# A change to a kernel

A Trainium2 kernel in Tile for eight cores. Each change is traced through the code before it is run; then its result is given, and at the end why.

## The inputs

From the reference program:

~~~python
kernel_name = 'mk_xattn_ffn_d2_seqx_r2_778531'
~~~

The reference program's inputs, by name, type and shape, before any split over the cores:

~~~text
x: bfloat16 [8, 512, 512]
ctx_768: bfloat16 [8, 512, 384]
L0_xattn_Wv: bfloat16 [256, 512]
L0_xattn_bv: bfloat16 [256]
L0_xattn_Wt: bfloat16 [256, 384]
L0_xattn_bt: bfloat16 [256]
L0_ffn_w1: bfloat16 [2048, 512]
L0_ffn_conv_w: bfloat16 [2048, 1, 3]
L0_ffn_conv_b: bfloat16 [2048]
L0_ffn_w2: bfloat16 [512, 2048]
L1_xattn_w_q: bfloat16 [512, 512]
L1_xattn_b_q: bfloat16 [512]
L1_xattn_w_k: bfloat16 [384, 512]
L1_xattn_b_k: bfloat16 [512]
L1_xattn_w_v: bfloat16 [384, 512]
L1_xattn_b_v: bfloat16 [512]
L1_xattn_w_o: bfloat16 [512, 512]
L1_xattn_b_o: bfloat16 [512]
L1_ffn_W_r: bfloat16 [512, 512]
L1_ffn_W_k: bfloat16 [512, 512]
L1_ffn_W_v: bfloat16 [512, 512]
L1_ffn_mu_r: bfloat16 [512]
L1_ffn_mu_k: bfloat16 [512]
~~~

## The kernel

This version passes the check below.

~~~python
from contextlib import ExitStack
from concourse import mybir
from concourse.masks import make_identity
F32 = mybir.dt.float32
BF16 = mybir.dt.bfloat16
U16 = mybir.dt.uint16
FP16 = mybir.dt.float16
ALU = mybir.AluOpType
ACT = mybir.ActivationFunctionType
AX = mybir.AxisListType
P = 128
GROUPS = [list(range(8))]
MAGIC = 12582912.0
EIGHT = ("core_a", "core_b", "hbm")
def input_shard_spec():
    return {
        "x": (EIGHT, None, None),
        "ctx_768": (EIGHT, None, None),
        "L0_ffn_w1": (EIGHT, None),
        "L0_ffn_w2": (None, EIGHT),
        "L1_ffn_W_r": (EIGHT, None),
        "L1_ffn_W_k": (EIGHT, None),
        "L1_ffn_W_v": (EIGHT, None),
    }
def kernel(tc, ins, outs):
    nc = tc.nc
    V, S, G, T = nc.vector, nc.scalar, nc.gpsimd, nc.tensor
    out = outs[0]
    with (
        tc.sbuf_pool(name="const", bufs=1) as cp,
        tc.sbuf_pool(name="work", bufs=2) as wp,
        tc.psum_pool(name="ps", bufs=1) as pp,
        ExitStack() as stack,
    ):
        def c(name, shape, dt=BF16):
            return cp.tile(shape, dt, name=name, tag=name)
        def w(name, shape, dt=BF16, bufs=2):
            return wp.tile(shape, dt, name=name, tag=name, bufs=bufs)
        def ca(name, shape, tag, dt=BF16):
            return cp.tile(shape, dt, name=name, tag=tag)
        def f512(name="f512"):
            return wp.tile([P, 512], F32, name=name, tag="f512", bufs=6)
        def one(shape, dt=F32):
            return pp.tile(shape, dt, name="one", tag="one", bufs=8)
        def send(cc, k, dst, src):
            return cc.remote_dma_broadcast_einops(dst, src, remote_sem=cc.sems[k], repeat="R p f -> S p R f")
        x_sb = ca("x_sb", [P, 4, 512], "x_sb")
        xr_ = ins["x"][0].rearrange("(i p) d -> p i d", p=P)
        nc.sync.dma_start(out=x_sb[:, 0:2, :], in_=xr_[:, 0:2, :])
        ctx = c("ctx", [P, 4, 384])
        nc.scalar.dma_start(out=ctx[:], in_=ins["ctx_768"][0].rearrange("(i p) d -> p i d", p=P))
        nc.sync.dma_start(out=x_sb[:, 2:4, :], in_=xr_[:, 2:4, :])
        Wt = c("Wt", [P, 2, 384])
        nc.scalar.dma_start(out=Wt[:], in_=ins["L0_xattn_Wt"][:, :].rearrange("(a p) d -> p a d", p=P))
        Wv = ca("Wv", [P, 2, 512], "Wv")
        nc.sync.dma_start(out=Wv[:], in_=ins["L0_xattn_Wv"][:, :].rearrange("(a p) d -> p a d", p=P))
        pro = ca("pro", [P, 4, 1024], "pro")
        w1s = pro[:, 0].rearrange("p (a d) -> p a d", a=2)
        nc.scalar.dma_start(out=w1s, in_=ins["L0_ffn_w1"][:, :].rearrange("(a p) d -> p a d", p=P))
        w2s = pro[:, 1].rearrange("p (a d) -> p a d", a=4)
        nc.sync.dma_start(out=w2s, in_=ins["L0_ffn_w2"][:, :].rearrange("(a p) h -> p a h", p=P))
        vecs0 = c("vecs0", [4, P])
        nc.gpsimd.dma_start(out=vecs0[0:2, :], in_=ins["L0_xattn_bv"][:].rearrange("(a p) -> a p", p=P))
        nc.gpsimd.dma_start(out=vecs0[2:4, :], in_=ins["L0_xattn_bt"][:].rearrange("(a p) -> a p", p=P))
        wrk = c("wrk", [P, 512])
        nc.scalar.dma_start(out=wrk[0:64, :], in_=ins["L1_ffn_W_r"][:, :])
        nc.sync.dma_start(out=wrk[64:128, :], in_=ins["L1_ffn_W_k"][:, :])
        wvv = c("wvv", [64, 512])
        nc.sync.dma_start(out=wvv[:], in_=ins["L1_ffn_W_v"][:, :])
        cw = c("cw", [16, 384])
        nc.sync.dma_start(out=cw[:], in_=ins["L0_ffn_conv_w"][:, :, :].rearrange("(a p) o j -> a (p o j)", p=P))
        wk = c("wk", [P, 3, 512])
        nc.sync.dma_start(out=wk[:], in_=ins["L1_xattn_w_k"][:, :].rearrange("(a p) d -> p a d", p=P))
        wvx = c("wvx", [P, 3, 512])
        nc.sync.dma_start(out=wvx[:], in_=ins["L1_xattn_w_v"][:, :].rearrange("(a p) d -> p a d", p=P))
        NV = 36
        vo = {}
        vecs = c("vecs", [NV, P])
        r0 = 0
        for nm, n in (("L0_ffn_conv_b", 16), ("L1_xattn_b_k", 4), ("L1_xattn_b_q", 4),
                      ("L1_xattn_b_v", 4), ("L1_ffn_mu_r", 4), ("L1_ffn_mu_k", 4)):
            nc.sync.dma_start(out=vecs[r0:r0 + n, :], in_=ins[nm][:].rearrange("(a p) -> a p", p=P))
            vo[nm] = r0
            r0 += n
        wq = c("wq", [P, 4, 512])
        nc.sync.dma_start(out=wq[:], in_=ins["L1_xattn_w_q"][:, :].rearrange("(a p) d -> p a d", p=P))
        wo = c("wo", [P, 4, 512])
        nc.sync.dma_start(out=wo[:], in_=ins["L1_xattn_w_o"][:, :].rearrange("(a p) d -> p a d", p=P))
        bo = c("bo", [P, 512])
        nc.sync.dma_start(out=bo[:], in_=ins["L1_xattn_b_o"][:].unsqueeze(0).to_broadcast([P, 512]))
        ident = c("ident", [P, P])
        make_identity(nc, ident[:])
        onesf = c("onesf", [P, P], F32)
        V.memset(onesf[:], 1.0)
        ones = c("ones", [P, P])
        V.memset(ones[:], 1.0)
        pick = c("pick", [P, 4, 32])
        G.memset(pick[:], 0.0)
        for g in range(4):
            G.memset(pick[:, g, :].rearrange("p (a b) -> p a b", b=4)[:, :, g:g + 1], 1.0)
        nhalf = c("nhalf", [P, 4], F32)
        G.memset(nhalf[:], -0.5)
        x3T = c("x3T", [P, 4, 514])
        G.memset(x3T[:, :, 0:2], 0.0)
        hsb = [ca(f"hs{k}", [P, 2, 514], f"hs{k}") for k in range(2)]
        for k in range(2):
            G.memset(hsb[k][:, :, 0:1], 0.0)
            G.memset(hsb[k][:, :, 513:514], 0.0)
        def col(nm, i):
            return vcol[:, vo[nm] + i:vo[nm] + i + 1]
        w12T = cp.tile([P, 16, 1024], BF16, name="w12T", tag="w12T")
        w1T = w12T[:, 0:8, :]
        w2T = w12T[:, 8:16, :]
        wffT = c("wffT", [P, 8, 768])
        totg = c("totg", [16, 8, 2], F32)
        wcc = stack.enter_context(tc.collective(replica_groups=GROUPS, shared_outs=[totg[:], w1T, w2T, wffT[:]], sems=4))
        def ev(eng, dst, src):
            if eng is S:
                S.copy(out=dst, in_=src)
            else:
                V.tensor_copy(dst, src)
        def normed(srcs):
            n = len(srcs)
            mv = w("mv", [P, 2, 2], F32, 6)
            for k, s in enumerate(srcs):
                st = w("bnst", [P, 6], F32, 4)
                V.bn_stats(out=st[:], in_=s)
                V.bn_aggr(out=mv[:, k, :], in_=st[:])
            rstd = w("rstd", [P, 2, 2], F32, 6)
            G.tensor_scalar(out=rstd[:, 1, 0:n], in0=mv[:, 0:n, 1], scalar1=1e-5, scalar2=None, op0=ALU.add)
            G.tensor_tensor(out=rstd[:, 0, 0:n], in0=rstd[:, 1, 0:n], in1=nhalf[:, 0:n], op=ALU.pow)
            xns = []
            for k, s in enumerate(srcs):
                xn = w("xn", [P, 512], BF16, 4)
                V.tensor_scalar(out=xn[:], in0=s, scalar1=mv[:, k, 0:1], scalar2=rstd[:, 0, k:k + 1], op0=ALU.subtract, op1=ALU.mult)
                xns.append(xn)
            return xns
        def flip(dst, srcs, nk, eng):
            n = len(srcs)
            ps = one([P, nk, n, P], BF16)
            for i, s in enumerate(srcs):
                for kt in range(nk):
                    T.transpose(ps[:, kt, i, :], s[:, kt * P:(kt + 1) * P], ident[:])
            ev(eng, dst, ps[:].rearrange("p k n f -> p k (n f)"))
        ctxT = c("ctxT", [P, 3, 512])
        xT = ca("xT", [P, 4, 512], "xT")
        WtT = ca("WtT", [P, 3, 256], "WtT")
        WvT = ca("WvT", [P, 4, 256], "WvT")
        pabs = c("pabs", [P, 2], F32)
        xn01 = normed([x_sb[:, i, :] for i in (0, 1)])
        xn23 = normed([x_sb[:, i, :] for i in (2, 3)])
        for k in range(2):
            junk = w("ta", [P, 1024], BF16, 3)
            S.activation(junk[:], pro[:, k], ACT.Abs, accum_out=pabs[:, k:k + 1])
        flip(ctxT[:, :, 0:256], [ctx[:, i, :] for i in (0, 1)], 3, V)
        flip(xT[:, :, 0:256], xn01, 4, S)
        flip(ctxT[:, :, 256:512], [ctx[:, i, :] for i in (2, 3)], 3, V)
        vps = one([P, 4], BF16)
        T.transpose(vps[:], vecs0[:], ident[0:4, 0:4])
        bvt = c("bvt", [P, 4], F32)
        V.tensor_copy(bvt[:], vps[:])
        flip(WtT[:], [Wt[:, a, :] for a in range(2)], 3, V)
        flip(xT[:, :, 256:512], xn23, 4, S)
        flip(WvT[:], [Wv[:, a, :] for a in range(2)], 4, V)
        ps = one([P, 2])
        T.matmul(ps[0:16, :], lhsT=onesf[:, 0:16], rhs=pabs[:], start=True, stop=True)
        tot = c("tot", [16, 2], F32)
        V.tensor_copy(tot[:], ps[0:16, :])
        inc0 = send(wcc, 3, totg[:], tot[:])
        wcc.wait_inc(wcc.sems[3], inc0, acquire=[totg[:]])
        w1raw = pro[:, 2]
        w2raw = pro[:, 3]
        ps = one([P, 4, 2, P], BF16)
        for kt in range(4):
            for a in range(2):
                T.transpose(ps[:, kt, a, :], w1s[:, a, kt * P:(kt + 1) * P], ident[:])
        S.copy(out=w1raw, in_=ps[:].rearrange("p k a f -> p (k a f)"))
        def project(dst, b0, wT, src, nk):
            y2 = w("ta", [P, 2, 512], BF16, 3)
            for m in range(2):
                ps = one([P, 512])
                for kt in range(nk):
                    T.matmul(ps[:], lhsT=wT[:, kt, m * P:(m + 1) * P], rhs=src[:, kt, :], start=kt == 0, stop=kt == nk - 1)
                bias = bvt[:, b0 + m:b0 + m + 1]
                V.tensor_scalar(out=dst[:, m, :], in0=ps[:], scalar1=bias, scalar2=None, op0=ALU.add)
                S.activation(y2[:, m, :], ps[:], ACT.Square, bias=bias)
            return y2
        def inv_norm(nm, y2):
            ps = one([P, 4])
            for i in range(4):
                for m in range(2):
                    T.matmul(ps[:, i:i + 1], lhsT=y2[:, m, i * P:(i + 1) * P], rhs=ones[:, 0:1], start=m == 0, stop=m == 1)
            ss = c(nm + "s", [P, 4], F32)
            V.tensor_scalar(out=ss[:], in0=ps[:], scalar1=1e-30, scalar2=None, op0=ALU.max)
            r = c(nm + "r", [P, 4], F32)
            G.tensor_tensor(out=r[:], in0=ss[:], in1=nhalf[:], op=ALU.pow)
            return ss, r
        tT = c("tT", [P, 2, 512])
        vT = c("vT", [P, 2, 512])
        t2 = project(tT, 2, WtT, ctxT, 3)
        v2 = project(vT, 0, WvT, xT, 4)
        ts_, rt = inv_norm("t", t2)
        vs_, rv = inv_norm("v", v2)
        rtp = one([P, 512])
        for i in range(4):
            dg = w("dgf", [P, P], F32, 4)
            V.tensor_scalar(out=dg[:], in0=ident[:], scalar1=rt[:, i:i + 1], scalar2=None, op0=ALU.mult)
            T.matmul(rtp[:, i * P:(i + 1) * P], lhsT=onesf[:], rhs=dg[:], start=True, stop=True)
        rts_ = ca("rts", [P, 512], "Wv", F32)
        S.copy(out=rts_[:], in_=rtp[:])
        si = c("si", [P, 4], F32)
        V.scalar_tensor_tensor(out=si[:], in0=vs_[:], scalar=1e8, in1=rv[:], op0=ALU.mult, op1=ALU.mult)
        tsum = c("tsum", [1, 2], F32)
        V.tensor_reduce(out=tsum[:], in_=totg[0:1].rearrange("p r f -> p f r"), axis=AX.X, op=ALU.add)
        ps = one([P, 2])
        T.matmul(ps[:], lhsT=onesf[0:1, :], rhs=tsum[:], start=True, stop=True)
        th = c("th", [P, 2], F32)
        V.tensor_scalar(out=th[:], in0=ps[:], scalar1=0.5 / (2048 * 512), scalar2=0.5e-5, op0=ALU.mult, op1=ALU.max)
        nth = c("nth", [P, 2], F32)
        V.tensor_scalar(out=nth[:], in0=th[:], scalar1=-1.0, scalar2=None, op0=ALU.mult)
        mean = c("mean", [P, 2], F32)
        V.tensor_scalar(out=mean[:], in0=th[:], scalar1=2.0, scalar2=None, op0=ALU.mult)
        def ternary(k, flat):
            ta = w("ta", [P, 1024], BF16, 3)
            tb = w("ta", [P, 1024], BF16, 3)
            V.tensor_scalar(out=ta[:], in0=flat, scalar1=th[:, k:k + 1], scalar2=None, op0=ALU.is_gt)
            V.tensor_scalar(out=tb[:], in0=flat, scalar1=nth[:, k:k + 1], scalar2=None, op0=ALU.is_lt)
            t = pro[:, k]
            V.tensor_tensor(out=t, in0=ta[:], in1=tb[:], op=ALU.subtract)
            return t
        inc1 = send(wcc, 0, w1T, ternary(0, w1raw))
        x1 = c("x1", [P, 4, 512], F32)
        xqT = ca("xqT", [P, 4, 512], "xqT")
        sm = c("sm", [P, 4, 8], F32)
        psds = []
        for i in range(4):
            ps = one([P, 512])
            for m in range(2):
                T.matmul(ps[:], lhsT=vT[:, m, i * P:(i + 1) * P], rhs=tT[:, m, :], start=m == 0, stop=m == 1)
            psds.append(ps)
        ps = one([P, NV], BF16)
        T.transpose(ps[:], vecs[:], ident[0:NV, 0:NV])
        vcol = c("vcol", [P, NV], F32)
        V.tensor_copy(vcol[:], ps[:])
        ps = one([P, 3, 16], BF16)
        for j in range(3):
            T.transpose(ps[:, j, :], cw[:].rearrange("a (p j) -> a p j", j=3)[:, :, j], ident[0:16, 0:16])
        cwc = c("cwc", [P, 16, 3])
        V.tensor_copy(cwc[:], ps[:].rearrange("p j m -> p m j"))
        kT = c("kT", [P, 4, 512])
        vat = c("vat", [P, 4, 512])
        def key_value(i):
            ps = one([P, 512])
            for kt in range(3):
                T.matmul(ps[:], lhsT=wk[:, kt, i * P:(i + 1) * P], rhs=ctxT[:, kt, :], start=kt == 0, stop=kt == 2)
            S.activation(kT[:, i, :], ps[:], ACT.Identity, bias=col("L1_xattn_b_k", i))
            ps = one([P, 512])
            for kt in range(3):
                T.matmul(ps[:], lhsT=ctxT[:, kt, i * P:(i + 1) * P], rhs=wvx[:, kt, :], start=kt == 0, stop=kt == 2)
            S.copy(out=vat[:, i, :], in_=ps[:])
        ds = []
        for i in range(4):
            A = f512()
            V.scalar_tensor_tensor(out=A[:], in0=rts_[:], scalar=si[:, i:i + 1], in1=psds[i][:], op0=ALU.min, op1=ALU.mult)
            V.scalar_tensor_tensor(out=x1[:, i, :], in0=A[:], scalar=rv[:, i:i + 1], in1=x_sb[:, i, :], op0=ALU.mult, op1=ALU.add, accum_out=sm[:, i, 0:1])
            V.tensor_scalar(out=sm[:, i, 1:2], in0=sm[:, i, 0:1], scalar1=-1.0 / 512, scalar2=None, op0=ALU.mult)
            d = f512()
            ds.append(d)
            S.activation(d[:], x1[:, i, :], ACT.Identity, bias=sm[:, i, 1:2])
            jk = w("jk", [P, 512])
            S.activation(jk[:], d[:], ACT.Square, accum_out=sm[:, i, 2:3])
            key_value(i)
            if i % 2 == 1:
                pr = slice(i - 1, i + 1)
                G.tensor_scalar(out=sm[:, pr, 3], in0=sm[:, pr, 2], scalar1=1.0 / 512, scalar2=1e-5, op0=ALU.mult, op1=ALU.add)
                G.tensor_tensor(out=sm[:, pr, 3], in0=sm[:, pr, 3], in1=nhalf[:, 0:2], op=ALU.pow)
        for pr in range(2):
            tl = (pr * 2, pr * 2 + 1)
            lo, hi = tl[0], tl[1] + 1
            for i in tl:
                V.tensor_reduce(out=sm[:, i, 4:5], in_=ds[i][:], axis=AX.X, op=ALU.max, apply_absolute_value=True)
            r_ = sm[:, lo:hi, 3]
            V.tensor_tensor(out=sm[:, lo:hi, 5], in0=sm[:, lo:hi, 4], in1=r_, op=ALU.mult)
            V.tensor_scalar(out=sm[:, lo:hi, 5], in0=sm[:, lo:hi, 5], scalar1=1e-5, scalar2=1.0 / 127.0, op0=ALU.max, op1=ALU.mult)
            V.reciprocal(out=sm[:, lo:hi, 6], in_=sm[:, lo:hi, 5])
            V.tensor_tensor(out=sm[:, lo:hi, 7], in0=sm[:, lo:hi, 6], in1=r_, op=ALU.mult)
            xqs = []
            for i in tl:
                d = ds[i]
                V.tensor_scalar(out=d[:], in0=d[:], scalar1=sm[:, i, 7:8], scalar2=MAGIC, op0=ALU.mult, op1=ALU.add)
                xq = w("xn", [P, 512], BF16, 4)
                V.tensor_scalar(out=xq[:], in0=d[:], scalar1=MAGIC, scalar2=sm[:, i, 5:6], op0=ALU.subtract, op1=ALU.mult)
                xqs.append(xq)
            flip(xqT[:, :, lo * P:hi * P], xqs, 4, S)
        ps = one([P, 2, 4, P], BF16)
        for hh in range(2):
            for a in range(4):
                T.transpose(ps[:, hh, a, :], w2s[:, a, hh * P:(hh + 1) * P], ident[:])
        S.copy(out=w2raw, in_=ps[:].rearrange("p k a f -> p (k a f)"))
        inc2 = send(wcc, 1, w2T, ternary(1, w2raw))
        cws = c("cws", [P, 16, 3], F32)
        V.tensor_scalar(out=cws[:], in0=cwc[:], scalar1=mean[:, 0:1], scalar2=None, op0=ALU.mult)
        PEC = (0, 3, 5, 6, 7)
        diag = ca("diag", [P, 2 * len(PEC), 3, P], "diag")
        for k, mp in enumerate(PEC):
            m = mp * 2
            G.tensor_tensor(out=diag[:, 2 * k:2 * k + 2], in0=ident[:].unsqueeze(1).unsqueeze(1).to_broadcast([P, 2, 3, P]),
                            in1=cwc[:, m:m + 2, :].unsqueeze(3).to_broadcast([P, 2, 3, P]), op=ALU.mult)
        wcc.wait_inc(wcc.sems[0], inc1, acquire=[w1T])
        hsil = ca("hsil", [P, 16, 512], "hsil")
        hmax = c("hmax", [P, 2, 512])
        def silu_max(mp, a, src, **kw):
            m = mp * 2 + a
            S.activation(hsil[:, m, :], src, ACT.Silu, **kw)
            single = mp >= 6
            if not single and a == 0:
                return
            lo = m if single else m - 1
            n = m + 1 - lo
            ab = hmax if mp == 0 else w("ta", [P, 2, 512], BF16, 3)
            V.tensor_scalar(out=ab[:, 0:n].bitcast(U16), in0=hsil[:, lo:m + 1, :].bitcast(U16), scalar1=0x7FFF, scalar2=None, op0=ALU.bitwise_and)
            if mp > 0:
                V.tensor_tensor(out=hmax[:, 0:n], in0=hmax[:, 0:n], in1=ab[:, 0:n], op=ALU.max)
            if mp == 5:
                V.tensor_tensor(out=hmax[:, 0, :], in0=hmax[:, 0, :], in1=hmax[:, 1, :], op=ALU.max)
        for mp in range(8):
            ps = []
            for a in range(2):
                ps.append(one([P, 512]))
                for kt in range(4):
                    T.matmul(ps[a][:], lhsT=w1T[:, mp, kt * 256 + a * P:kt * 256 + (a + 1) * P], rhs=xqT[:, kt, :], start=kt == 0, stop=kt == 3)
            if mp in PEC:
                k = PEC.index(mp)
                hs = hsb[k % 2]
                for a in range(2):
                    S.activation(hs[:, a, 1:513], ps[a][:], ACT.Identity, scale=mean[:, 0:1])
                for a in range(2):
                    pc = one([P, 512])
                    for j in range(3):
                        T.matmul(pc[:], lhsT=diag[:, 2 * k + a, j, :], rhs=hs[:, a, j:j + 512], start=j == 0, stop=j == 2)
                    silu_max(mp, a, pc[:], bias=col("L0_ffn_conv_b", mp * 2 + a))
            else:
                ys = []
                for a in range(2):
                    m = mp * 2 + a
                    y = f512()
                    S.activation(y[:], ps[a][:], ACT.Identity, scale=cws[:, m, 1:2], bias=col("L0_ffn_conv_b", m))
                    V.scalar_tensor_tensor(out=y[:, 1:512], in0=ps[a][:, 0:511], scalar=cws[:, m, 0:1], in1=y[:, 1:512], op0=ALU.mult, op1=ALU.add)
                    V.scalar_tensor_tensor(out=y[:, 0:511], in0=ps[a][:, 1:512], scalar=cws[:, m, 2:3], in1=y[:, 0:511], op0=ALU.mult, op1=ALU.add)
                    ys.append(y)
                for a in range(2):
                    silu_max(mp, a, ys[a][:])
        wffr = c("wffr", [P, 4, 192])
        ps = one([P, 4, 256], BF16)
        for kt in range(4):
            T.transpose(ps[:, kt, 0:P], wrk[:, kt * P:(kt + 1) * P], ident[:])
            T.transpose(ps[:, kt, P:P + 64], wvv[:, kt * P:(kt + 1) * P], ident[0:64, 0:64])
        S.copy(out=wffr[:, :, 0:P], in_=ps[:, :, 0:P])
        S.activation(wffr[:, :, P:192], ps[:, :, P:192], ACT.Copy, scale=0.5)
        inc3 = send(wcc, 2, wffT[:], wffr[:].rearrange("p a d -> p (a d)"))
        wcc.wait_inc(wcc.sems[1], inc2, acquire=[w2T])
        wcc.wait_inc(wcc.sems[2], inc3, acquire=[wffT[:]])
        stack.close()
        wf = wffT[:].rearrange("p r (k q f) -> p r k q f", k=4, q=3)
        wkf = c("wkf", [P, 4, 512])
        for kt in range(4):
            G.tensor_copy(wkf[:, kt, :].rearrange("p (r f) -> p r f", r=8), wf[:, :, kt, 1, :])
        ps = one([P, 4, P], BF16)
        for i in range(4):
            T.transpose(ps[:, i, :], hmax[:, 0, i * P:(i + 1) * P], ident[:])
        hm = w("hm", [P, 4], F32)
        V.tensor_reduce(out=hm[:], in_=ps[:], axis=AX.X, op=ALU.max)
        V.tensor_scalar(out=hm[:], in0=hm[:], scalar1=1e-5, scalar2=1.0 / 127.0, op0=ALU.max, op1=ALU.mult)
        hscb = w("hscb", [P, 4])
        with nc.allow_low_precision("scale row is applied in bf16 and inverted from the same value"):
            V.reciprocal(out=hscb[:], in_=hm[:])
        ps = one([P, 512])
        for i in range(4):
            dg = w("dg", [P, P], BF16, 4)
            V.tensor_scalar(out=dg[:], in0=ident[:], scalar1=hscb[:, i:i + 1], scalar2=None, op0=ALU.mult)
            T.matmul(ps[:, i * P:(i + 1) * P], lhsT=ones[:], rhs=dg[:], start=True, stop=True)
        hrow = c("hrow", [P, 512])
        S.copy(out=hrow[:], in_=ps[:])
        hinv = w("hinv", [P, 4], F32)
        V.reciprocal(out=hinv[:], in_=hscb[:])
        V.tensor_scalar(out=hinv[:], in0=hinv[:], scalar1=mean[:, 1:2], scalar2=None, op0=ALU.mult)
        hq = hsil
        for m in range(16):
            h16 = w("h16", [P, 512], FP16)
            V.tensor_tensor(out=h16[:], in0=hsil[:, m, :], in1=hrow[:], op=ALU.mult)
            V.tensor_scalar(out=hq[:, m, :], in0=h16[:], scalar1=MAGIC, scalar2=MAGIC, op0=ALU.add, op1=ALU.subtract)
        bvb = ca("bvb", [P, 6, P], "WtT")
        for g in range(4):
            G.tensor_copy(bvb[:, g, :], col("L1_xattn_b_v", g).to_broadcast([P, P]))
        ps = one([P, 512])
        for g in range(4):
            T.matmul(ps[:], lhsT=bvb[:, g, :], rhs=wo[:, g, :], start=g == 0, stop=g == 3)
        bof = ca("bof", [P, 512], "WvT", F32)
        V.tensor_tensor(out=bof[:], in0=ps[:], in1=bo[:], op=ALU.add)
        x2b = ca("x2b", [P, 4, 512], "pro", F32)
        x2T = ca("x2T", [P, 4, 512], "xT")
        qT = ca("qT", [P, 4, 512], "xqT")
        oT = ca("oT", [P, 4, 512], "x_sb")
        sc = 1.0 / float(32.0 ** 0.5)
        def down(ch):
            pd = [one([P, 512]) for _ in range(2)]
            def part(lo, hi):
                for m in range(lo, hi):
                    for ii in range(2):
                        i = ch * 2 + ii
                        T.matmul(pd[ii][:], lhsT=hq[:, m, i * P:(i + 1) * P], rhs=w2T[:, m // 2, (m % 2) * 512:(m % 2 + 1) * 512], start=m == 0, stop=m == 15)
            return pd, part
        def stages_q(ch, pd, ae):
            cs = slice(ch * 256, ch * 256 + 256)
            tl = (ch * 2, ch * 2 + 1)
            st = {}
            def s0():
                for ii, i in enumerate(tl):
                    V.scalar_tensor_tensor(out=x1[:, i, :], in0=pd[ii][:], scalar=hinv[:, i:i + 1], in1=x1[:, i, :], op0=ALU.mult, op1=ALU.add)
                st["xn"] = normed([x1[:, i, :] for i in tl])
            def s1():
                flip(x2T[:, :, cs], st["xn"], 4, ae)
                for i in tl:
                    G.tensor_tensor(out=x2b[:, i, :], in0=x1[:, i, :], in1=bof[:], op=ALU.add)
            def s2(mm):
                ps = one([P, 2, 256])
                for a in range(2):
                    for kt in range(4):
                        T.matmul(ps[:, a, :], lhsT=wq[:, kt, (mm * 2 + a) * P:(mm * 2 + a + 1) * P], rhs=x2T[:, kt, cs], start=kt == 0, stop=kt == 3)
                for a in range(2):
                    if ae is S and a == 0:
                        S.activation(qT[:, mm * 2 + a, cs], ps[:, a, :], ACT.Identity, bias=col("L1_xattn_b_q", mm * 2 + a))
                    else:
                        V.tensor_scalar(out=qT[:, mm * 2 + a, cs], in0=ps[:, a, :], scalar1=col("L1_xattn_b_q", mm * 2 + a), scalar2=None, op0=ALU.add)
            return [s0, s1, lambda: s2(0), lambda: s2(1)]
        difs = [ca(f"dif{k}", [P, 1028], f"hs{k}") for k in range(2)]
        ous = ca("ous", [P, 30 * 64], "diag", F32)
        def attention(t0, n, fill, pooled):
            cs = slice(t0, t0 + n)
            nb = 512 // n
            sets = [(g, kp) for g in range(4) for kp in range(4 // nb)]
            def scores(s):
                g, kp = sets[s]
                pss = [one([P, nb, n]) for _ in range(4)]
                for b in range(nb):
                    kt = kp * nb + b
                    for j in range(4):
                        T.matmul(pss[j][:, b, :], lhsT=kT[j * 32:(j + 1) * 32, g, kt * P:(kt + 1) * P], rhs=qT[j * 32:(j + 1) * 32, g, cs], start=True, stop=True)
                return pss
            if pooled:
                psum = one([P, n])
                oU = []
            nxt = scores(0)
            for s, (g, kp) in enumerate(sets):
                if kp == 0:
                    po = one([P, 2, 256])
                    last = {}
                    pts = {}
                for j in range(4):
                    pt = w("pt", [P, nb, n], BF16, 14)
                    S.activation(pt[:], nxt[j][:], ACT.Exp, scale=sc)
                    for b in range(nb):
                        pts[kp * nb + b, j] = pt[:, b, :]
                if s + 1 < len(sets):
                    nxt = scores(s + 1)
                for b in range(nb):
                    kt = kp * nb + b
                    for j in range(4):
                        hd = (g * 4 + j) * 32
                        last[j] = T.matmul(po[j * 32:(j + 1) * 32, 0, 0:n], lhsT=vat[:, kt, hd:hd + 32], rhs=pts[kt, j], start=kt == 0, stop=kt == 3)
                if pooled:
                    for b in range(nb):
                        kt = kp * nb + b
                        for j in range(4):
                            T.matmul(psum[j * 32:(j + 1) * 32, :], lhsT=pick[:, g, :], rhs=pts[kt, j], start=g == 0 and kt == 0, stop=g == 3 and kt == 3)
                    if kp == 4 // nb - 1:
                        u = ous[:, t0 * 4 + g * n:t0 * 4 + (g + 1) * n]
                        S.copy(out=u, in_=po[:, 0, 0:n])
                        oU.append(u)
                elif kp == 4 // nb - 1:
                    for kt in range(4):
                        for j in range(4):
                            mm = T.matmul(po[j * 32:(j + 1) * 32, 1, 0:n], lhsT=ones[:, 0:32], rhs=pts[kt, j], start=kt == 0, stop=kt == 3)
                            if kt == 0:
                                tc.add_manual_dep(mm.ins, last[j].ins.name, mybir.DependencyInfo(mybir.DependencyClass.NoSync, mybir.DependencyReason.DATA), reason="one accumulation group at a time in a bank")
                    rs_ = w("rs", [P, 256], F32)
                    V.reciprocal(out=rs_[:, 0:n], in_=po[:, 1, 0:n])
                    V.tensor_tensor(out=oT[:, g, cs], in0=po[:, 0, 0:n], in1=rs_[:, 0:n], op=ALU.mult)
                if fill:
                    fill.pop(0)()
            if pooled:
                rc = w("rs", [P, 256], F32)
                V.reciprocal(out=rc[:, 0:n], in_=psum[:])
                for g in range(4):
                    rb = w("rb", [P, 256], F32)
                    V.stream_shuffle(out=rb[:, 0:n], in_=rc[:, 0:n], mask=[g] * 32)
                    V.tensor_tensor(out=oT[:, g, cs], in0=oU[g], in1=rb[:, 0:n], op=ALU.mult)
        x3 = x1
        late = ca("late", [P, 16, 512], "hsil")
        xrT, xkT, kact = (late[:, 4 * k:4 * k + 4, :] for k in range(3))
        fin = late[:, 12:16, :].rearrange("p i d -> p (i d)")
        allf = cp.tile([P, 16384], BF16, name="allf", tag="w12T")
        def stages_tail(t0, n, hot):
            cs = slice(t0, t0 + n)
            tl = range(t0 // P, (t0 + n) // P)
            cur, prev = x3T[:, :, 2 + t0:2 + t0 + n], x3T[:, :, 1 + t0:1 + t0 + n]
            st = {}
            def s0():
                pss = []
                for i in tl:
                    ps = one([P, 512])
                    for g in range(4):
                        T.matmul(ps[:], lhsT=oT[:, g, i * P:(i + 1) * P], rhs=wo[:, g, :], start=g == 0, stop=g == 3)
                    pss.append(ps)
                for i, ps in zip(tl, pss):
                    V.tensor_tensor(out=x3[:, i, :], in0=ps[:], in1=x2b[:, i, :], op=ALU.add)
                st["xn"] = normed([x3[:, i, :] for i in tl])
            def s1():
                flip(cur, st["xn"], 4, S)
                dif = difs[0 if hot and t0 == 384 else 1 if hot else 0][:, 0:4 * n].rearrange("p (k f) -> p k f", k=4)
                (V if hot else G).tensor_tensor(out=dif, in0=cur, in1=prev, op=ALU.subtract)
                for kt in range(4):
                    V.scalar_tensor_tensor(out=xkT[:, kt, cs], in0=dif[:, kt, :], scalar=col("L1_ffn_mu_k", kt), in1=prev[:, kt, :], op0=ALU.mult, op1=ALU.add)
                if hot:
                    for kt in range(4):
                        V.scalar_tensor_tensor(out=xrT[:, kt, cs], in0=dif[:, kt, :], scalar=col("L1_ffn_mu_r", kt), in1=prev[:, kt, :], op0=ALU.mult, op1=ALU.add)
                else:
                    G.tensor_tensor(out=dif, in0=dif, in1=vcol[:, vo["L1_ffn_mu_r"]:vo["L1_ffn_mu_r"] + 4].unsqueeze(2).to_broadcast([P, 4, n]), op=ALU.mult)
                    G.tensor_tensor(out=xrT[:, :, cs], in0=dif, in1=prev, op=ALU.add)
            mb = 512 // n
            def s2():
                for mm in range(4 // mb):
                    ps = one([P, mb, n])
                    for a in range(mb):
                        for kt in range(4):
                            T.matmul(ps[:, a, :], lhsT=wkf[:, kt, (mm * mb + a) * P:(mm * mb + a + 1) * P], rhs=xkT[:, kt, cs], start=kt == 0, stop=kt == 3)
                    kr = w("kr", [P, mb, n])
                    if hot:
                        S.activation(kr[:], ps[:], ACT.Relu)
                    else:
                        V.tensor_scalar(out=kr[:], in0=ps[:], scalar1=0.0, scalar2=None, op0=ALU.max)
                    (V if hot else G).tensor_tensor(out=kact[:, mm * mb:(mm + 1) * mb, cs], in0=kr[:], in1=kr[:], op=ALU.mult)
            def s3():
                st["r"] = []
                for i in tl:
                    ps = one([P, 512])
                    for kt in range(4):
                        T.matmul(ps[:], lhsT=xrT[:, kt, i * P:(i + 1) * P], rhs=wf[:, :, kt, 0, :], start=kt == 0, stop=kt == 3)
                    rt_ = f512()
                    S.activation(rt_[:], ps[:], ACT.Tanh, scale=0.5)
                    st["r"].append(rt_)
            def s4():
                for i, rt_ in zip(tl, st["r"]):
                    ps = one([P, 512])
                    for kt in range(4):
                        T.matmul(ps[:], lhsT=kact[:, kt, i * P:(i + 1) * P], rhs=wf[:, :, kt, 2, :], start=kt == 0, stop=kt == 3)
                    V.scalar_tensor_tensor(out=rt_[:], in0=rt_[:], scalar=1.0, in1=ps[:], op0=ALU.add, op1=ALU.mult)
                    (V if hot else G).tensor_tensor(out=fin[:, i * 512:(i + 1) * 512], in0=rt_[:], in1=x3[:, i, :], op=ALU.add)
            return [s0, s1, s2, s3, s4]
        chunks = ((0, 256), (256, 128), (384, 128))
        fcc = [None]
        incs = {}
        def slot(k):
            t0, n = chunks[k]
            return allf[:, t0 * 32:(t0 + n) * 32].rearrange("p (r f) -> p r f", r=8)
        def put(k):
            t0, n = chunks[k]
            if fcc[0] is None:
                fcc[0] = stack.enter_context(tc.collective(replica_groups=GROUPS, shared_outs=[slot(j) for j in range(len(chunks))], sems=len(chunks)))
            incs[k] = send(fcc[0], k, slot(k), fin[:, t0 * 4:(t0 + n) * 4])
        def get(k):
            t0, n = chunks[k]
            fcc[0].wait_inc(fcc[0].sems[k], incs[k], acquire=[slot(k)])
            for i in range(n // P):
                nc.sync.dma_start(out=out[:, t0 + i * P:t0 + (i + 1) * P, :].rearrange("r p d -> p r d"), in_=slot(k).rearrange("p r (i d) -> p r i d", d=512)[:, :, i, :])
        def nop():
            pass
        pd0, part0 = down(0)
        part0(0, 16)
        q0 = stages_q(0, pd0, S)
        q0[0]()
        pd1, part1 = down(1)
        part1(0, 9)
        for f in q0[1:]:
            f()
        q1 = stages_q(1, pd1, S)
        attention(*chunks[0], [lambda: part1(9, 13), lambda: (part1(13, 16), q1[0]()), nop, q1[1], q1[2], q1[3]], True)
        f0 = stages_tail(*chunks[0], False)
        f1 = stages_tail(*chunks[1], True)
        f2 = stages_tail(*chunks[2], True)
        attention(*chunks[1], f0[0:1] + [nop] + f0[1:2], True)
        attention(*chunks[2], [*f0[2:4], lambda: (f0[4](), f1[0](), put(0)), f1[1]], False)
        get(0)
        f1[2]()
        f2[0]()
        f1[3]()
        f1[4]()
        put(1)
        for f in f2[1:]:
            f()
        put(2)
        get(1)
        get(2)
        stack.close()
~~~

## The check

Each version is built for the chip and then run in the instruction-level simulator with its race detector on. The run must end, and the outputs must be finite and agree with the reference within bounds. A version can fail by a data race, a semaphore race, a deadlock, NaN or inf, wrong values, a read of memory that it has not written, or a refusal by the build. The simulator fills memory that was never written with NaN and refuses most reads of bytes that still belong to an earlier tile. Tile gives a tile its slot at its first write; tiles of one tag take their slots in the order in which the code first writes them, while other ready work may be reordered; a deadlock over slots is found when the kernel is built. The race detector takes semaphore waits and drains, with what follows from them, as order. Queue order serves between TensorE's matmuls and transposes, except in the row-tile case below; on another engine it does not order a compute instruction's write after an earlier compute instruction's read, whatever the distance. It also counts as data races, when nothing orders them, two engines on one PSUM bank and 32-partition quadrant, reads included; two matmuls from different row tiles of one tiling mode into one bank and quadrant; and two Pool instructions in which different Q7 cores both read or both write the same 16 partitions, the cores being counted from each operand's start partition. A wait on an engine's compute instruction covers its earlier compute instructions. Most reads of SBUF or PSUM bytes last written under another tensor's name are refused, padding included.

## Change 1, to the kernel above

~~~diff
--- before.py
+++ after.py
@@ -11,6 +11,7 @@
 P = 128
 GROUPS = [list(range(8))]
 MAGIC = 12582912.0
+LIMIT = 60.0
 EIGHT = ("core_a", "core_b", "hbm")
 def input_shard_spec():
     return {
@@ -98,6 +99,10 @@
         G.memset(pick[:], 0.0)
         for g in range(4):
             G.memset(pick[:, g, :].rearrange("p (a b) -> p a b", b=4)[:, :, g:g + 1], 1.0)
+        blk = c("blk", [P, 4, 16])
+        G.memset(blk[:], 0.0)
+        for j in range(4):
+            G.memset(blk[j * 32:(j + 1) * 32].rearrange("p g h -> p (g h)")[:, j::20], 1.0)
         nhalf = c("nhalf", [P, 4], F32)
         G.memset(nhalf[:], -0.5)
         x3T = c("x3T", [P, 4, 514])
@@ -433,6 +438,18 @@
                     else:
                         V.tensor_scalar(out=qT[:, mm * 2 + a, cs], in0=ps[:, a, :], scalar1=col("L1_xattn_b_q", mm * 2 + a), scalar2=None, op0=ALU.add)
             return [s0, s1, lambda: s2(0), lambda: s2(1)]
+        nmax = c("nmax", [16, 3], F32)
+        def norms(k, src, n):
+            ps = one([16, 512])
+            for g in range(4):
+                sq = w("sq", [P, 512])
+                G.tensor_tensor(out=sq[:, 0:n], in0=src[:, g, :], in1=src[:, g, :], op=ALU.mult)
+                T.matmul(ps[:, 0:n], lhsT=blk[:, g, :], rhs=sq[:, 0:n], start=g == 0, stop=g == 3)
+            V.tensor_reduce(out=nmax[:, k:k + 1], in_=ps[:, 0:n], axis=AX.X, op=ALU.max)
+        def unsafe():
+            V.tensor_tensor(out=nmax[:, 0:1], in0=nmax[:, 0:1], in1=nmax[:, 1:2], op=ALU.max)
+            V.tensor_tensor(out=nmax[:, 0:1], in0=nmax[:, 0:1], in1=nmax[:, 2:3], op=ALU.mult)
+            V.tensor_scalar(out=flag[:], in0=nmax[:, 0:1], scalar1=(LIMIT / sc) ** 2, scalar2=None, op0=ALU.is_gt)
         difs = [ca(f"dif{k}", [P, 1028], f"hs{k}") for k in range(2)]
         ous = ca("ous", [P, 30 * 64], "diag", F32)
         def attention(t0, n, fill, pooled):
@@ -495,6 +512,29 @@
                     rb = w("rb", [P, 256], F32)
                     V.stream_shuffle(out=rb[:, 0:n], in_=rc[:, 0:n], mask=[g] * 32)
                     V.tensor_tensor(out=oT[:, g, cs], in0=oU[g], in1=rb[:, 0:n], op=ALU.mult)
+        def safe_attention():
+            for i in range(4):
+                ts = slice(i * P, i * P + P)
+                for g in range(4):
+                    po = one([P, P])
+                    for j in range(4):
+                        hp = slice(j * 32, j * 32 + 32)
+                        ps = one([P, 512])
+                        T.matmul(ps[:], lhsT=qT[hp, g, ts], rhs=kT[hp, g, :], start=True, stop=True)
+                        mx = w("mx", [P, 4], F32)
+                        V.tensor_reduce(out=mx[:, 0:1], in_=ps[:], axis=AX.X, op=ALU.max)
+                        V.tensor_scalar(out=mx[:, 1:2], in0=mx[:, 0:1], scalar1=-sc, scalar2=None, op0=ALU.mult)
+                        pn = w("pt", [P, 512], BF16, 14)
+                        S.activation(pn[:], ps[:], ACT.Exp, scale=sc, bias=mx[:, 1:2], accum_out=mx[:, 2:3])
+                        V.reciprocal(out=mx[:, 3:4], in_=mx[:, 2:3])
+                        pm = w("pt", [P, 512], BF16, 14)
+                        V.tensor_scalar(out=pm[:], in0=pn[:], scalar1=mx[:, 3:4], scalar2=None, op0=ALU.mult)
+                        pT = w("pt", [P, 4, P], BF16, 14)
+                        flip(pT[:], [pm[:]], 4, V)
+                        hd = (g * 4 + j) * 32
+                        for kt in range(4):
+                            T.matmul(po[hp, :], lhsT=vat[:, kt, hd:hd + 32], rhs=pT[:, kt, :], start=kt == 0, stop=kt == 3)
+                    V.tensor_copy(oT[:, g, ts], po[:])
         x3 = x1
         late = ca("late", [P, 16, 512], "hsil")
         xrT, xkT, kact = (late[:, 4 * k:4 * k + 4, :] for k in range(3))
@@ -560,13 +600,17 @@
         chunks = ((0, 256), (256, 128), (384, 128))
         fcc = [None]
         incs = {}
+        flag = c("flag", [16, 1], F32)
+        flags = c("flags", [16, 8, 1], F32)
         def slot(k):
             t0, n = chunks[k]
             return allf[:, t0 * 32:(t0 + n) * 32].rearrange("p (r f) -> p r f", r=8)
-        def put(k):
+        def put(k, with_flag=False):
             t0, n = chunks[k]
             if fcc[0] is None:
-                fcc[0] = stack.enter_context(tc.collective(replica_groups=GROUPS, shared_outs=[slot(j) for j in range(len(chunks))], sems=len(chunks)))
+                fcc[0] = stack.enter_context(tc.collective(replica_groups=GROUPS, shared_outs=[flags[:]] * with_flag + [slot(j) for j in range(len(chunks))], sems=len(chunks) + with_flag))
+                if with_flag:
+                    incs["flag"] = send(fcc[0], len(chunks), flags[:], flag[:])
             incs[k] = send(fcc[0], k, slot(k), fin[:, t0 * 4:(t0 + n) * 4])
         def get(k):
             t0, n = chunks[k]
@@ -575,6 +619,7 @@
                 nc.sync.dma_start(out=out[:, t0 + i * P:t0 + (i + 1) * P, :].rearrange("r p d -> p r d"), in_=slot(k).rearrange("p r (i d) -> p r i d", d=512)[:, :, i, :])
         def nop():
             pass
+        norms(2, kT, 512)
         pd0, part0 = down(0)
         part0(0, 16)
         q0 = stages_q(0, pd0, S)
@@ -588,8 +633,8 @@
         f0 = stages_tail(*chunks[0], False)
         f1 = stages_tail(*chunks[1], True)
         f2 = stages_tail(*chunks[2], True)
-        attention(*chunks[1], f0[0:1] + [nop] + f0[1:2], True)
-        attention(*chunks[2], [*f0[2:4], lambda: (f0[4](), f1[0](), put(0)), f1[1]], False)
+        attention(*chunks[1], f0[0:1] + [lambda: norms(0, qT[:, :, 0:256], 256)] + f0[1:2] + [lambda: (norms(1, qT[:, :, 256:512], 256), unsafe())], True)
+        attention(*chunks[2], [*f0[2:4], lambda: (f0[4](), f1[0](), put(0, 1)), f1[1]], False)
         get(0)
         f1[2]()
         f2[0]()
@@ -599,6 +644,24 @@
         for f in f2[1:]:
             f()
         put(2)
+        fcc[0].wait_inc(fcc[0].sems[3], incs["flag"], acquire=[flags[:]])
+        fs = c("fs", [16, 1], F32)
+        V.tensor_reduce(out=fs[:], in_=flags[:], axis=AX.XY, op=ALU.add)
+        ps = one([1, 1])
+        T.matmul(ps[:], lhsT=fs[:], rhs=onesf[0:16, 0:1], start=True, stop=True)
+        fi = c("fi", [1, 1], mybir.dt.int32)
+        V.tensor_copy(fi[:], ps[:])
         get(1)
         get(2)
         stack.close()
+        redo = nc.values_load(fi[0:1, 0:1], min_val=0, max_val=128)
+        with tc.If(redo > 0):
+            safe_attention()
+            fcc[0] = None
+            for k, ch in enumerate(chunks):
+                for f in stages_tail(*ch, False):
+                    f()
+                put(k)
+            for k in range(len(chunks)):
+                get(k)
+            stack.close()
~~~

### Trace

1. The hunks, in order:
- `LIMIT = 60.0`, a constant.
- `blk` [128,4,16] BF16, tag "blk", zeroed by Pool, then four Pool memsets of ones at partitions 0, 32, 64 and 96.
- `nmax` [16,3] F32; `norms` with tag "sq" [128,512] BF16, two bufs, and a "one" PSUM tile; `unsafe`, which writes `flag`.
- `safe_attention`, with tag "mx", "pt" tiles and "one" tiles.
- `flag`, `flags`; `put` gains a flag send on semaphore 3.
- `norms(2, kT, 512)` before `down(0)`; norms calls in the fill list of chunk 1; `put(0, 1)`.
- The tail: flag wait, `fs`, matmul, `fi`, `values_load`, `tc.If` with a second tail and collective.

2. The `blk` indices. Flattened, column g*16+h; `[:, j::20]` over 64 columns gives j, 20+j, 40+j, 60+j. For g=3, j=3 that is 63, which is h=15=g*4+j. The mask puts head g*4+j on partitions 32j..32j+31, as `qT` and `kT` are laid out. The indices are right.

3. Are the `blk` memsets ordered? `G.memset(blk[:], 0.0)` starts at partition 0, so core 2 writes partitions 32-47. For j=1 the second memset starts at 32, so core 0, counted from the operand's start, writes 32-47. Those are different cores on the same bytes, and the Trainium skill states that consecutive Pool instructions are not a barrier between Q7 cores. All earlier Pool operands of the kernel start at partition 0, so this is a new case. The dependency is a write after a write that Tile tracks; whether it emits a wait inside one engine is not in the printed lines. It stays open as a possible race.

4. `norms`. Squares on Pool go from SBUF to SBUF, which is legal; `T.matmul(ps[:, 0:n], lhsT=blk[:, g, :], ...)` gives 16 rows in one bank, with start at g=0 and stop at g=3. `tensor_reduce` reads one PSUM tensor. `kT` was filled by `key_value(0..3)` long before. For chunk 1, n=128, nb=4, so there are four sets: fills are f0[0], norms(0), f0[1], then norms(1) with unsafe. `qT[:, :, 256:512]` is written by `q1[2]`, `q1[3]` in the fourth to sixth of the eight sets of chunk 0. Every source is written first.

5. PSUM slots at norms(0): `psum`, `po` and four `nxt` make 6 of 8; norms needs one. Slots suffice.

6. `unsafe`: the columns of `nmax` 0, 1 and 2 all exist; the product of squared norms is compared with (60/sc)², and sc is defined above. `flag` is created later in the text, but before the call. `put(0, 1)` follows `unsafe()`, which ran in the last set of chunk 1, so the flag is written before its send.

7. Collective: `[flags[:]] * with_flag` with 1 is a one-item list; sems = 3+1 = 4, slots use 0..2 and the flag 3. `flags` [16,8,1] matches `totg` [16,8,2] in form. The wait on `sems[3]` precedes `stack.close()`. Each core sums the same 8×16 flags, so redo is equal on all cores and the maximum is 128.

8. The redo path: `x2b`, `qT`, `kT`, `vat`, `wkf`, `wffT` keep their tags and have no later owner; `x3` is rewritten from `x2b`. In `safe_attention` each `po[hp, :]` group sits in its own quadrant, so its start clears only that quadrant. The score matmuls of different row tiles go to separate "one" tiles. Nothing fails here on its face. Whether a collective may open inside `tc.If` is not shown.

9. SBUF space. Limit: 224 KiB active minus 16 KiB of DMA scratch, which the Trainium skill gives as about 208 KiB = 212992 bytes per partition. Each tag costs bufs times its largest tile, padded to 32 bytes. The const pool, before the change, as a running total:
- x_sb 4096, ctx 3072, Wt 1536, Wv 2048, pro 8192: 18944.
- vecs0 256, wrk 1024, wvv 1024, cw 768, wk 3072, wvx 3072, vecs 256: 28416.
- wq 4096, wo 4096, bo 1024, ident 256, onesf 512, ones 256, pick 256, nhalf 32: 38944.
- x3T 4128, hs0 and hs1 4160, w12T 32768, wffT 12288, totg 64: 92352.
- ctxT 3072, xT 4096, WtT 1536, WvT 2048, pabs, bvt and tot 96: 103200.
- tT and vT 4096, the four norm vectors 128, si 32, tsum, th, nth and mean 128: 107584.
- x1 8192, xqT 4096, sm 128, vcol 160, cwc 96, kT and vat 8192, cws 192: 128640.
- diag 7680, hsil 16384, hmax 2048, wffr 1536, wkf 4096, hrow 1024: 161408.

10. The work pool:
- f512 6×2048 = 12288; mv 192, bnst 128, rstd 192: 12800.
- xn 4096, ta 6144, dgf 2048, jk 2048: 27136.
- hm, hscb and hinv 192, dg 1024, h16 2048: 30400.
- pt 14×1024 = 14336, rs 2048, rb 2048, kr 2048: 50880.

The sum before the change is 161408 + 50880 = 212288, which leaves 704 bytes. This agrees with the passing build.

11. What the change adds: blk 4×16×2 = 128; sq 2×1024 = 2048; nmax 32; mx 2×32 = 64; flag 32, flags 32, fs 32, fi 32. That is 2400 bytes. The new "pt" tiles fit their 1024-byte slots and cost nothing. 212288 + 2400 = 214688, which exceeds 212992 by 1696. Does any removed tile or shared tag pay for it? The diff removes no tile, and every new name has its own tag through `c(...)` or `w(...)`. "sq" alone exceeds the 704 spare bytes. The pools stay open to the end of the kernel, so no earlier pool returns space.

12. Weighing. The space overflow is met when the kernel is built, before any simulated instruction, and does not depend on a schedule. The `blk` memsets are a possible race behind it, and the collective in the conditional is unknown. The one reserve is that the 208 KiB limit is stated as approximate; a limit at least 1.7 KiB higher would let the build go on. The forecast is that the build refuses the kernel for lack of SBUF.

Verdict before the run: the build refuses it (chance of passing: 11 in 100).

### Result

The version was refused by the build.

~~~text
ValueError: Not enough space for pool "work" with 51.75 kb per partition, max_allocated=0 in MemoryType.SB. There was 49.9375 kb per partition left
Pool allocated at kernel.py:38
~~~

## Trying a fix

Steps 9 to 12 found it: "work" needs 51.75 kb, which is step 10's 50880 bytes plus `sq` 2048 and `mx` 64; 49.9375 kb remains, so 1856 bytes are missing. Dead `jk` slots can carry the squares. Step 3's open overlap of Pool cores on `blk` is mended too.

~~~diff
--- before.py
+++ after.py
@@ -101,7 +101,7 @@
             G.memset(pick[:, g, :].rearrange("p (a b) -> p a b", b=4)[:, :, g:g + 1], 1.0)
         blk = c("blk", [P, 4, 16])
-        G.memset(blk[:], 0.0)
+        V.memset(blk[:], 0.0)
         for j in range(4):
-            G.memset(blk[j * 32:(j + 1) * 32].rearrange("p g h -> p (g h)")[:, j::20], 1.0)
+            V.memset(blk[j * 32:(j + 1) * 32].rearrange("p g h -> p (g h)")[:, j::20], 1.0)
         nhalf = c("nhalf", [P, 4], F32)
         G.memset(nhalf[:], -0.5)
@@ -443,5 +443,5 @@
             ps = one([16, 512])
             for g in range(4):
-                sq = w("sq", [P, 512])
+                sq = w("jk", [P, 512])
                 G.tensor_tensor(out=sq[:, 0:n], in0=src[:, g, :], in1=src[:, g, :], op=ALU.mult)
                 T.matmul(ps[:, 0:n], lhsT=blk[:, g, :], rhs=sq[:, 0:n], start=g == 0, stop=g == 3)
~~~

The squares take two existing 1024-byte slots, so "work" falls to 50944 bytes against 51136 left, a margin of 192. The `jk` tiles have no reader and precede `norms`, so no slot cycle arises. The `blk` memsets leave Pool, where different cores would write partitions 32 to 127. The remaining risk lies in `values_load` and in the second collective inside `tc.If`, which the refusal hid. Chance of passing: 70 in 100.

The patched version passed the check.

The run confirms that the renamed tag closes the shortage. It does not show that the `blk` hunk was needed. The patch cures the fault for the check and was not run on a chip. The change stays whole; the squares give up slots of their own and now wait for the "jk" slots. Whether the redo arm in `tc.If` ran is not shown.

## Why change 1 failed

In SBUF, tiles of one tag share `bufs` slots, each sized to the largest tile and padded to 32 bytes, and without `offset=` every tag adds to its pool. The trace's work sum, together with the slots of `sq` and `mx`, bears this out to the byte. The change also puts 288 bytes into "const", the pool opened first. The original kernel, with neither these nor `sq` and `mx`, has 544 bytes to spare.

On a chip. The build refuses this version, so no program exists and nothing reaches a chip.

The trace in hindsight. The forecast of the trace was right. The tile sums of steps 10 and 11 decided it.

False: step 10, "leaves 704 bytes"; the message implies 544. Step 11, "by 1696"; the shortage is 1856. Both measure step 9's count against 212992: 161696 const bytes plus the 51136 left make 212832, 160 below 212992; what holds those 160 is not printed. Step 12's "1.7 KiB" comes from the same count; by the message the space left would have to grow by 1856 bytes, about 1.8 KiB. Step 4, "fourth to sixth": `q1[2]` and `q1[3]` fill the fifth and sixth sets.

Step 3's remark on earlier Pool operands rests on the unprinted `make_identity`. These two runs do not judge its possible race: the refusal came before any simulated instruction, and the patched version has the `blk` memsets on the Vector engine. The collective inside `tc.If` was accepted by the build.

To carry over. When a change adds a pool tag to a kernel whose SBUF is nearly full, sum bufs times the padded largest tile for every tag and compare with the space left, then see whether an existing tag, whose slots are large enough and whose tiles are dead by then, can carry the new tile.
